# A change to a kernel

A Trainium2 kernel in Tile. Each change is traced through the code before it is run; then its result is given, and at the end why.

## The inputs

The reference program's inputs, by name, type and shape:

~~~text
x: float32 [4, 256, 56, 56]
L0_conv_w1: float32 [32, 256]
L0_conv_b1: float32 [32]
L0_conv_w2: float32 [32, 256]
L0_conv_b2: float32 [32]
L0_conv_w3: float32 [256, 256]
L0_conv_b3: float32 [256]
L0_conv_wp: float32 [2, 2]
L0_conv_bp: float32 [2]
L0_conv_bn1_g: float32 [34]
L0_conv_bn1_b: float32 [34]
L0_conv_bn1_m: float32 [34]
L0_conv_bn1_v: float32 [34]
L0_conv_cw1: float32 [32, 34]
L0_conv_bn2_g: float32 [32]
L0_conv_bn2_b: float32 [32]
L0_conv_bn2_m: float32 [32]
L0_conv_bn2_v: float32 [32]
L0_conv_cw2: float32 [32, 32]
L0_conv_cb2: float32 [32]
L1_attn_qkv_w: float32 [768, 256]
L1_attn_qkv_b: float32 [768]
L1_attn_proj_w: float32 [256, 256]
L1_attn_proj_b: float32 [256]
L1_ffn_attention_mask: float32 [8, 1, 1, 4096]
L1_ffn_wr: float32 [256, 1]
L1_ffn_br: float32 [1]
L1_ffn_w1: float32 [256, 1024]
L1_ffn_b1: float32 [1024]
L1_ffn_w2: float32 [1024, 256]
L1_ffn_b2: float32 [256]
~~~

## The kernel

This version passes the check below. Parts that the changes do not touch are left out, as marked.

~~~python
from contextlib import ExitStack
import concourse.bass as bass
import concourse.tile as tile
from concourse import mybir
from concourse._compat import with_exitstack
F32 = mybir.dt.float32
BF16 = mybir.dt.bfloat16
AF = mybir.ActivationFunctionType
ALU = mybir.AluOpType
AX = mybir.AxisListType
PSUM = bass.MemoryType.PSUM
DRAM = bass.MemoryType.DRAM
P = 128
NB = 4
C = 256
H = W = 56
HW = H * W
KS = 7
PAD = 3
KK = KS * KS
WP = W + 2 * PAD
REL = 32
SH = 8
BN_EPS = GN_EPS = 1e-5
LN_EPS = 1e-5
NH = 8
DH = 32
SCALE = DH**-0.5
# ... lines 29 to 31 left out
CH = 8 * W
NCH = HW // CH
NT = (HW + P - 1) // P
# ... lines 35 to 41 left out
COL = {name: i for i, name in enumerate(COLS)}
def view(t, offset, dims):
    return bass.AP(t.tensor, t.offset + offset, [list(t.ap[0])] + [list(d) for d in dims])
# ... lines 45 to 53 left out
ROW, COLUMN = 0, 1
SLOTS = (
# ... lines 56 to 61 left out
RB = 4
# ... lines 63 to 66 left out
def conv_layer(ctx: ExitStack, tc: tile.TileContext, d, xs: bass.AP):
    nc = tc.nc
    x = d["x"]
    const = ctx.enter_context(tc.tile_pool(name="conv_const", bufs=1))
    dram = ctx.enter_context(tc.tile_pool(name="conv_dram", bufs=1, space=DRAM))
# ... lines 72 to 93 left out
    same = const.tile([P, P], F32, name="same")
    nc.scalar.dma_start(same, d["same"])
    eps = const.tile([P, 1], F32, name="eps")
    nc.vector.memset(eps, GN_EPS)
    col = lambda name: par[:, COL[name] : COL[name] + 1]
# ... lines 99 to 105 left out
    prp = ctx.enter_context(tc.tile_pool(name="pre_psum", bufs=1, space=PSUM))
    with tc.tile_pool(name="pos", bufs=1) as pp:
# ... lines 108 to 112 left out
        for i in range(0, PLANE, CH):
# ... lines 114 to 118 left out
            pt = pp.tile([2, CH], F32, tag="pt", name=f"pt{i}", bufs=3)
# ... lines 120 to 124 left out
        for j in range(2):
# ... lines 126 to 129 left out
            for t, (ki, kj, way, taps) in enumerate(SLOTS):
                src = ppd[j, ki : ki + 1, kj : kj + 1]
# ... lines 132 to 141 left out
        nc.scalar.activation(cen, cen, AF.Relu, bias=tp1, scale=sp1)
# ... lines 143 to 148 left out
    sp = ctx.enter_context(tc.tile_pool(name="pre_small", bufs=2))
    stp = ctx.enter_context(tc.tile_pool(name="stag", bufs=1))
    ap = ctx.enter_context(tc.tile_pool(name="a12", bufs=3))
    x3p = ctx.enter_context(tc.tile_pool(name="x3", bufs=2))
# ... lines 153 to 157 left out
    mm = ctx.enter_context(tc.tile_pool(name="mm", bufs=2, space=PSUM))
    accp = ctx.enter_context(tc.tile_pool(name="acc", bufs=2, space=PSUM))
    zp = ctx.enter_context(tc.tile_pool(name="z", bufs=1, space=PSUM))
    ve, te, se, sy = (
        InOrder(tc, e) for e in (nc.vector, nc.tensor, nc.scalar, nc.sync)
    )
    blocks = [(n, b) for n in range(NB) for b in range(H // RB)]
    held = {}
    def statistics(n):
        xv = x[n].rearrange("(c p) f -> p c f", p=P)
        st = sp.tile([P, 2, NCH, 6], F32, tag="st", name=f"st{n}")
# ... lines 169 to 188 left out
        rs = sp.tile([P, 2], F32, tag="rs", name=f"rs{n}")
# ... lines 190 to 194 left out
    def planes(n, q):
        gm, rs = held["norm", n]
        f = slice(q * CH, (q + 1) * CH)
        at = f"{n}_{q}"
# ... lines 199 to 206 left out
        pt = prp.tile([P, 512], F32, tag="pre", name=f"p12_{at}")
# ... lines 208 to 219 left out
        for g in range(2):
            pt = prp.tile([P, 512], F32, tag="pre", name=f"p3_{at}_{g}")
# ... lines 222 to 232 left out
        rows = stag[:, :2].rearrange("p a h w -> p (a h) w")
# ... lines 234 to 237 left out
        for _ in range(3):
# ... lines 239 to 247 left out
        for of, to in places:
# ... lines 249 to 255 left out
    def shifted(n, b, c, w, which):
        for way, t, rows in ((COLUMN, c, RB + 2 * PAD), (ROW, w, RB)):
            for g in range(4):
                off = b * RB * WP + (g * WP if way == ROW else g)
# ... lines 260 to 269 left out
    def load_values(k):
        n, b = blocks[k]
        xc = x3p.tile([P, SH, RB + 2 * PAD, WP], F32, tag="xc", name=f"xc_{k}")
# ... lines 273 to 281 left out
    def load_relation(k):
# ... lines 283 to 287 left out
        src = a1d[n, :, b * FB4 : (b + 1) * FB4]
# ... lines 289 to 293 left out
    def relation(k):
# ... lines 295 to 298 left out
        for i, (a, z) in enumerate(GROUPS):
            m = z - a
            ki, kj, way, taps = SLOTS[a]
            pn = taps * REL
            pos = yp.tile([8, 4, FB4], F32, tag="pos", name=f"pos_{k}_{i}")
            sy.dma_start(pos[:, :m], posd[:, a:z, b * FB4 : (b + 1) * FB4])
            first = patch(ac, aw, a, 0)
# ... lines 306 to 318 left out
            p1 = mm.tile([P, 4, 256], F32, tag="mm", name=f"p1_{k}_{i}")
# ... lines 320 to 328 left out
            p2 = mm.tile([P, 4, 256], F32, tag="mm", name=f"p2_{k}_{i}")
# ... lines 330 to 334 left out
    def softmax(k):
# ... lines 336 to 351 left out
        for a, e in ((0, 7), (7, 10), (10, 13)):
            pn = SLOTS[a][3] * REL
# ... lines 354 to 360 left out
        for t in range(NS):
            pn = SLOTS[t][3] * REL
            te.matmul(
                z[:, 0, :FB4], same[:pn], lg[:pn, t], start=t == 0, stop=t == NS - 1,
                skip_group_check=True,
# ... lines 366 to 372 left out
    def values(k):
        xc, xw, xr = held["x", k]
        lg = held.pop(("lg", k))
        acc = accp.tile([P, 512], F32, tag="acc", name=f"acc_{k}")
        held["acc", k] = acc
        def add(t, pn, pr):
            for j in range(4):
                te.matmul(
                    acc[j * REL : (j + 1) * REL, : 2 * FB4], same[:pn, :REL],
                    pr[:pn, 2 * j : 2 * j + 2], start=t == 0, stop=t == NS - 1,
                    skip_group_check=True,
                )
        last = None
        for t in range(NS):
            pn = SLOTS[t][3] * REL
# ... lines 388 to 395 left out
            if last:
                add(*last)
            last = t, pn, pr
            yield
        add(*last)
    def finish(k):
        n, b = blocks[k]
        f = slice(b * FB4, (b + 1) * FB4)
        _, _, xr = held.pop(("x", k))
        acc, rz = held.pop(("acc", k)), held.pop(("rz", k))
        yield
        o = smp.tile([P, 2, FB4], F32, tag="o", name=f"o_{k}")
        ve.tensor_tensor(
            o, acc[:, : 2 * FB4].rearrange("p (s f) -> p s f", s=2),
            rz.unsqueeze(1).to_broadcast([P, 2, FB4]), ALU.mult,
        )
        nc.gpsimd.tensor_tensor(xr, xr, o, ALU.add)
        for _ in range(3):
            yield
        for j in range(4):
            sy.dma_start(quarters(xs, n, j)[:, :, f], xr[j * REL : (j + 1) * REL])
    def whole(steps):
        for _ in steps:
            pass
    whole(statistics(0))
    for q in range(NCH):
        whole(planes(0, q))
    nk = len(blocks)
    for k in range(-2, nk + 1):
# ... lines 425 to 430 left out
        steps = []
        for at, make in ((k, values), (k + 1, softmax), (k + 2, relation), (k - 1, finish)):
            if 0 <= at < nk:
                steps.append(make(at))
        n, b = divmod(k, H // RB)
        if 0 <= k < nk and n + 1 < NB:
            if b == 0:
                steps.append(statistics(n + 1))
            elif b <= NCH:
                steps.append(planes(n + 1, b - 1))
        while steps:
            steps = [s for s in steps if next(s, held) is not held]
class InOrder:
    def __init__(self, tc, engine):
        self.tc, self.engine = tc, engine
    def __getattr__(self, name):
        of = getattr(self.engine, name)
        return lambda *a, **k: self.tc.keep_in_program_order(of(*a, **k))
def layer_norm(nc, ps, pool, mean_w, eps, src, dst, n, width, at):
    p = ps.tile([P, 2, 512], F32, tag="mm", name=f"ln_p_{at}")
    for c in range(2):
        nc.tensor.matmul(p[:, 0, :n], mean_w, src[:, c], start=c == 0, stop=c == 1)
    xc = pool.tile([P, 2, width], F32, tag="ln_xc", name=f"ln_xc_{at}")
    nc.vector.tensor_tensor(
        xc[:, :, :n], src, p[:, 0:1, :n].to_broadcast([P, 2, n]), ALU.subtract
    )
    nc.scalar.activation(dst, xc[:, :, :n], AF.Square)
    for c in range(2):
        nc.tensor.matmul(p[:, 1, :n], mean_w, dst[:, c], start=c == 0, stop=c == 1)
    rs = pool.tile([P, 1, width], F32, tag="ln_rs", name=f"ln_rs_{at}")
    nc.scalar.activation(rs[:, 0, :n], p[:, 1, :n], AF.Sqrt, bias=eps)
    nc.vector.reciprocal(rs[:, 0, :n], rs[:, 0, :n])
    nc.vector.tensor_tensor(
        dst, xc[:, :, :n], rs[:, :, :n].to_broadcast([P, 2, n]), ALU.mult
    )
NP = DH * (DH - 1) // 2
NF = 512
FB = NF // P
LS = 2 * DH + 1
@with_exitstack
# ... lines 471 to 476 stand in the diff
    kp = ctx.enter_context(tc.tile_pool(name="k", bufs=2))
# ... lines 478 to 492 stand in the diff
    ident = const.tile([P, P], F32, name="aident")
    nc.sync.dma_start(ident, d["ident"])
    pairs = const.tile([P, NF], F32, name="pairs")
    nc.sync.dma_start(pairs, d["pairs"])
    pair_to = const.tile([P, FB + 1, P], F32, name="pair_to")
# ... lines 498 to 504 stand in the diff
    mean_w = const.tile([P, P], F32, name="amean")
    nc.vector.memset(mean_w, 1.0 / C)
    eps = const.tile([P, 1], F32, name="aeps")
    nc.vector.memset(eps, LN_EPS)
    NKV = 4
    vts, lss = [], []
    for i in range(NKV):
        v = const.tile([P, 2, 3, DH], F32, name=f"v{i}")
        nc.gpsimd.memset(v[:, :, 1], 1.0)
        ls = const.tile([P, 4, LS], F32, name=f"ls{i}")
        nc.gpsimd.memset(ls[:, :, 2 * DH :], 1.0)
# ... lines 516 to 733 stand in the diff
    const = ctx.enter_context(tc.tile_pool(name="ffn_const", bufs=1))
    tp = ctx.enter_context(tc.tile_pool(name="ft", bufs=2))
    up = ctx.enter_context(tc.tile_pool(name="u", bufs=2))
    rp = ctx.enter_context(tc.tile_pool(name="rank", bufs=2))
    lnp = ctx.enter_context(tc.tile_pool(name="ffn_ln", bufs=2))
    hp = ctx.enter_context(tc.tile_pool(name="h", bufs=2))
    cp = ctx.enter_context(tc.tile_pool(name="cmp", bufs=4))
    mm = ctx.enter_context(tc.tile_pool(name="ffn_mm", bufs=2, space=PSUM))
    ps1 = ctx.enter_context(tc.tile_pool(name="ffn_ps1", bufs=2, space=PSUM))
    ps2 = ctx.enter_context(tc.tile_pool(name="ffn_ps2", bufs=1, space=PSUM))
    par = const.tile([P, len(COLS)], F32, name="fpar")
    nc.sync.dma_start(par, d["par"])
    col = lambda name: par[:, COL[name] : COL[name] + 1]
    w1 = const.tile([P, 2, FF], F32, name="fw1")
    nc.sync.dma_start(w1, d["ffn_w1"].rearrange("(c p) o -> p c o", p=P))
    w2 = const.tile([P, FF // P, C], F32, name="fw2")
    nc.sync.dma_start(w2, d["ffn_w2"].rearrange("(c p) o -> p c o", p=P))
    ident = const.tile([P, P], F32, name="fident")
    nc.sync.dma_start(ident, d["ident"])
    later = const.tile([P, P], F32, name="later")
    nc.sync.dma_start(later, d["later"])
    mean_w = const.tile([P, P], F32, name="fmean")
    nc.vector.memset(mean_w, 1.0 / C)
    eps = const.tile([P, 1], F32, name="feps")
    nc.vector.memset(eps, LN_EPS)
    ones = const.tile([P, P], BF16, name="ones")
    nc.vector.memset(ones, 1.0)
    wr = const.tile([P, 2, P], F32, name="wr")
    for c in range(2):
        nc.vector.tensor_copy(wr[:, c], col(f"wr_{c}").to_broadcast([P, P]))
    full = HW // P
    for b in range(NB):
        t = tp.tile([P, 2, HW], F32, tag="t", name=f"ft{b}")
        u = up.tile([P, 2, HW], F32, tag="u", name=f"u{b}")
        wrow = rp.tile([P, HW], F32, tag="wrow", name=f"wrow{b}")
        for q in range(NCH):
            f = slice(q * CH, (q + 1) * CH)
            nc.sync.dma_start(t[:, :, f], ts[b, :, f].rearrange("(c p) f -> p c f", p=P))
        for q in range(NCH):
            f = slice(q * CH, (q + 1) * CH)
            at = f"f{b}_{q}"
            layer_norm(nc, mm, lnp, mean_w, eps, t[:, :, f], u[:, :, f], CH, CH, at)
# ... lines 776 to 778 left out
            nc.scalar.activation(wrow[:, f], p[:, :CH], AF.Identity, bias=col("br"))
            nc.gpsimd.tensor_tensor(t[:, :, f], t[:, :, f], u[:, :, f], ALU.add)
        wcol = rp.tile([P, NT], F32, tag="wcol", name=f"wcol{b}")
        for m in range(0, full, 8):
            e = min(full, m + 8)
            diag = rp.tile([P, 8, P], F32, tag="diag", name=f"diag{b}_{m}", bufs=1)
            nc.vector.tensor_tensor(
                diag[:, : e - m], wrow[:, m * P : e * P].rearrange("p (t f) -> p t f", f=P),
                ident.unsqueeze(1).to_broadcast([P, e - m, P]), ALU.mult,
            )
            nc.vector.tensor_reduce(wcol[:, m:e], diag[:, : e - m], AX.X, ALU.add)
        if full < NT:
            n = HW - full * P
            last = rp.tile([P, 8, P], F32, tag="diag", name=f"last{b}", bufs=1)
            nc.vector.tensor_tensor(
                last[:n, 0, :n], wrow[:n, full * P :], ident[:n, :n], ALU.mult
            )
            nc.vector.tensor_reduce(wcol[:n, full:], last[:n, 0, :n], AX.X, ALU.add)
        for q in range(NCH):
            f0, f1 = q * CH, (q + 1) * CH
            at = f"{b}_{q}"
            pr = ps1.tile([P, 512], F32, tag="ps1", name=f"pr_{at}")
            for m in range(NT):
                m0 = m * P
                mn = min(P, HW - m0)
                before = cp.tile([P, CH], BF16, tag="cmp", name=f"cmp_{at}_{m}")
                wj = wcol[:mn, m : m + 1]
                a, z = min(max(m0, f0), f1), min(max(m0 + mn, f0), f1)
                if f0 < a:
                    nc.vector.tensor_scalar(
                        before[:mn, : a - f0], wrow[:mn, f0:a], wj, None, ALU.is_lt
                    )
                if z < f1:
                    nc.vector.tensor_scalar(
                        before[:mn, z - f0 :], wrow[:mn, z:f1], wj, None, ALU.is_le
                    )
                if a < z:
                    eq = cp.tile([P, P], BF16, tag="eq", name=f"eq_{at}_{m}")
                    nc.vector.scalar_tensor_tensor(
                        eq[:mn, : z - a], wrow[:mn, a:z], wj, later[:mn, a - m0 : z - m0],
                        ALU.is_le, ALU.mult,
                    )
                    nc.vector.scalar_tensor_tensor(
                        before[:mn, a - f0 : z - f0], wrow[:mn, a:z], wj, eq[:mn, : z - a],
                        ALU.is_lt, ALU.max,
                    )
                nc.tensor.matmul(
                    pr[:, :CH], ones[:mn], before[:mn], start=m == 0, stop=m == NT - 1
                )
            mw = cp.tile([P, CH], F32, tag="mw", name=f"mw_{at}", bufs=2)
            nc.vector.scalar_tensor_tensor(
                mw, pr[:, :CH], float(TOPK), wrow[:, f0:f1], ALU.is_lt, ALU.mult
            )
            h = hp.tile([P, FF // P, CH], F32, tag="h", name=f"h_{at}")
            for k in range(0, FF // P, 2):
                p = mm.tile([P, 2, 512], F32, tag="mm", name=f"ph_{at}_{k}")
                for i in range(2):
# ... lines 836 to 840 left out
                    nc.scalar.activation(
                        h[:, k + i], p[:, i, :CH], AF.Gelu_apprx_tanh, bias=col(f"fb1_{k + i}")
# ... lines 843 to 845 left out
            for c in range(2):
# ... lines 847 to 849 left out
                        start=k == 0, stop=k == FF // P - 1,
                    )
                nc.vector.scalar_tensor_tensor(
                    y[:, c], p[:, c, :CH], col(f"fb2_{c}"), mw, ALU.add, ALU.mult
                )
            nc.vector.tensor_tensor(y, y, t[:, :, f0:f1], ALU.add)
            nc.sync.dma_start(out[b, :, f0:f1].rearrange("(c p) f -> p c f", p=P), y)
def tile_hybrid(tc: tile.TileContext, d, out: bass.AP):
    with tc.tile_pool(name="scratch", bufs=1, space=DRAM) as dram:
        xs = dram.tile([NB, C, HW], F32, name="xs")
        ts = dram.tile([NB, C, HW], F32, name="ts")
        conv_layer(tc, d, xs)
        attn_layer(tc, d, xs, ts)
        ffn_layer(tc, d, ts, out)
def pair_constants():
    import numpy as np
    i, j = np.triu_indices(DH, 1)
    n = np.arange(NP)
    eye = np.eye(DH, dtype=np.float32)
    pairs = np.zeros((DH, NF), np.float32)
    pairs[i, n] = pairs[j, n] = 1
    to_sq = np.zeros((NF, DH), np.float32)
    to_sq[n, i] = to_sq[n, j] = -0.5
    pair_to = np.zeros((FB + 1, P, P), np.float32)
    pair_to[:FB] = np.tile(to_sq.reshape(FB, P, DH), (1, 1, 4))
    pair_to[FB] = 0.5 * np.eye(P, dtype=np.float32)
    rest_to = np.zeros((LS, NF + 2 * P), np.float32)
    rest_to[:DH, :NF] = -0.5 * pairs
    rest_to[2 * DH, NP] = CSHIFT * CSHIFT
    rest_to[:DH, NF : NF + P] = np.tile(0.5 + DH / 2 * eye, (1, 4))
# ... lines 880 to 886 stand in the diff
        "pair_to": pair_to.transpose(1, 0, 2),
        "rest_to": rest_to,
        "unit": unit,
        "own": own,
    }
def layouts(inputs):
    import numpy as np
    f = lambda k: np.asarray(inputs[k])
    c = lambda k: f(f"L0_conv_{k}")
    rep = lambda a: np.tile(a, NB)
    cols = {}
    for k in "gbmv":
        cols[f"bn1_{k}"] = rep(c(f"bn1_{k}")[:REL])
        cols[f"bn2_{k}"] = rep(c(f"bn2_{k}"))
    cols["b1"], cols["b2"], cols["cb2"] = rep(c("b1")), rep(c("b2")), rep(c("cb2"))
    def halves(name, a, n=2):
        for i in range(n):
            cols[f"{name}_{i}"] = a[i * P : (i + 1) * P]
    halves("b3", c("b3").reshape(REL, SH).T.reshape(-1))
    halves("q", f("L1_attn_qkv_b")[:C])
    halves("k", f("L1_attn_qkv_b")[C : 2 * C])
    halves("pb", f("L1_attn_proj_b"))
    halves("fb1", f("L1_ffn_b1"), 8)
    halves("fb2", f("L1_ffn_b2"))
    cols["br"] = np.tile(f("L1_ffn_br"), P)
    halves("wr", f("L1_ffn_wr")[:, 0])
    def diag(w):
        out = np.zeros((P, P), np.float32)
        for n in range(NB):
            out[n * REL : (n + 1) * REL, n * REL : (n + 1) * REL] = w.T
        return out
    def reflected(n):
        lin = np.linspace(-1.0, 1.0, n, dtype=np.float32)
        return np.pad(lin, PAD, mode="reflect")
    g = np.arange(P) // (C // 32)
    cw1 = c("cw1")
    return {
        "x": f("x").reshape(NB, C, HW),
        "par": np.stack([cols[k] for k in COLS], axis=1),
        "par_pos": np.repeat(
            np.stack([c(f"bn1_{k}")[REL:] for k in "gbmv"], axis=1), 4 * NS, axis=0
        ),
        "ident": np.eye(P, dtype=np.float32),
        "turn": np.stack([np.roll(np.eye(P, dtype=np.float32), r, axis=0) for r in (64, 32)], 1),
        "same": np.tile(np.eye(REL, dtype=np.float32), (4, 4)),
        "gavg": (g[:, None] == g[None, :]).astype(np.float32) / np.float32(C // 32),
        "later": (np.arange(P)[None, :] > np.arange(P)[:, None]).astype(np.float32),
        "loc": np.stack(
            [
                np.broadcast_to(reflected(W)[None, :], (WP, WP)),
                np.broadcast_to(reflected(H)[:, None], (WP, WP)),
            ]
        ).reshape(2, WP * WP),
        "wpT": c("wp").T,
        "bp": c("bp")[:, None],
        "w12T": np.concatenate([c("w1"), c("w2")]).T,
        "w3T": c("w3").reshape(REL, SH, C).transpose(1, 0, 2).reshape(C, C).T,
        "cw1_diag": diag(cw1[:, :REL]),
        "cw1_pos": np.einsum("gh,oj->gjho", np.eye(4), cw1[:, REL:]).reshape(8, P)
        .astype(np.float32),
        "cw2_diag": diag(c("cw2")),
# ... lines 948 to 954 stand in the diff
def kernel(**inputs):
    import numpy as np
    import concourse.bacc as bacc
    from concourse.bass_utils import run_bass_kernel_spmd
    nc = bacc.Bacc("TRN2", target_bir_lowering=False, num_devices=1)
    arrays, d = {}, {}
    for name, a in layouts(inputs).items():
        a = np.ascontiguousarray(a)
        arrays[f"in_{name}"] = a
        d[name] = nc.dram_tensor(
            f"in_{name}", a.shape, mybir.dt.from_np(a.dtype), kind="ExternalInput"
        ).ap()
    out = nc.dram_tensor("out", (NB, C, HW), F32, kind="ExternalOutput").ap()
    with tile.TileContext(nc) as tc:
        tile_hybrid(tc, d, out)
    r = run_bass_kernel_spmd(nc, [arrays], core_ids=[0])
    return r.results[0]["out"].reshape(NB, C, H, W)
~~~

## The check

Each version is built for the chip and then run in the instruction-level simulator with its race detector on. The run must end, and the outputs must be finite and agree with the reference within bounds. A version can fail by a data race, a semaphore race, a deadlock, NaN or inf, wrong values, a read of memory that it has not written, or a refusal by the build. The simulator fills memory that was never written with NaN and refuses most reads of bytes that still belong to an earlier tile. Tile gives a tile its slot at its first write; tiles of one tag take their slots in the order in which the code first writes them, while other ready work may be reordered; a deadlock over slots is found when the kernel is built. The race detector takes semaphore waits and drains, with what follows from them, as order. Queue order serves between TensorE's matmuls and transposes, except in the row-tile case below; on another engine it does not order a compute instruction's write after an earlier compute instruction's read, whatever the distance. It also counts as data races, when nothing orders them, two engines on one PSUM bank and 32-partition quadrant, reads included; two matmuls from different row tiles of one tiling mode into one bank and quadrant; and two Pool instructions in which different Q7 cores both read or both write the same 16 partitions, the cores being counted from each operand's start partition. A wait on an engine's compute instruction covers its earlier compute instructions. Most reads of SBUF or PSUM bytes last written under another tensor's name are refused, padding included.

## Change 1, to the kernel above

~~~diff
--- before.py
+++ after.py
@@ -471,6 +471,7 @@
 def attn_layer(ctx: ExitStack, tc: tile.TileContext, d, xs: bass.AP, ts: bass.AP):
     nc = tc.nc
     const = ctx.enter_context(tc.tile_pool(name="attn_const", bufs=1))
+    dram = ctx.enter_context(tc.tile_pool(name="attn_dram", bufs=3, space=DRAM))
     tp = ctx.enter_context(tc.tile_pool(name="t", bufs=3))
     xnp = ctx.enter_context(tc.tile_pool(name="xn", bufs=2))
     lnp = ctx.enter_context(tc.tile_pool(name="attn_ln", bufs=2))
@@ -478,15 +479,20 @@
     php = ctx.enter_context(tc.tile_pool(name="phi", bufs=4))
     cp = ctx.enter_context(tc.tile_pool(name="coef", bufs=2))
     stp = ctx.enter_context(tc.tile_pool(name="sums", bufs=1))
+    qp = ctx.enter_context(tc.tile_pool(name="q", bufs=2))
     outp = ctx.enter_context(tc.tile_pool(name="attn_out", bufs=2))
     mm = ctx.enter_context(tc.tile_pool(name="attn_mm", bufs=2, space=PSUM))
-    accp = ctx.enter_context(tc.tile_pool(name="attn_acc", bufs=2, space=PSUM))
+    accp = ctx.enter_context(tc.tile_pool(name="attn_acc", bufs=1, space=PSUM))
+    sm = ctx.enter_context(tc.tile_pool(name="attn_sm", bufs=1, space=PSUM))
+    ve, te, se, sy = (
+        InOrder(tc, e) for e in (nc.vector, nc.tensor, nc.scalar, nc.sync)
+    )
     par = const.tile([P, len(COLS)], F32, name="apar")
     nc.sync.dma_start(par, d["par"])
     col = lambda name: par[:, COL[name] : COL[name] + 1]
     wqkv = const.tile([P, 2, 3 * C], F32, name="wqkv")
     nc.sync.dma_start(wqkv, d["qkv_wT"].rearrange("(c p) o -> p c o", p=P))
-    wo = const.tile([P, 2, C], F32, name="wo")
+    wo = const.tile([P, 4, C], F32, name="wo")
     nc.sync.dma_start(wo, d["proj_wT"].rearrange("(c p) o -> p c o", p=P))
     kvb = const.tile([P, 2, C], F32, name="kvb")
     nc.sync.dma_start(kvb, d["kv_b"].unsqueeze(0).to_broadcast([P, 2, C]))
@@ -498,7 +504,7 @@
     nc.sync.dma_start(pair_to, d["pair_to"])
     rest_to = const.tile([LS, NF + 2 * P], F32, name="rest_to")
     nc.sync.dma_start(rest_to, d["rest_to"])
-    own = const.tile([P, 4, DH], F32, name="own")
+    own = const.tile([P, 4, 2, DH], F32, name="own")
     nc.sync.dma_start(own, d["own"])
     unit = const.tile([P, 2], F32, name="unit")
     nc.sync.dma_start(unit, d["unit"])
@@ -516,218 +522,328 @@
         vts.append(v)
         lss.append(ls)
     QB = 512
-    nkv = 0
-    for b in range(NB):
-        xn = xnp.tile([P, 2, HW], F32, tag="xn", name=f"xn_{b}")
-        for q in range(0, HW, QB):
+    TILES = [(k, i) for k in range(FB) for i in range(2)]
+    xns, held = {}, {}
+    def load(b, q, tag):
+        t = tp.tile([P, 2, CH], F32, tag=tag, name=f"{tag}{b}_{q}")
+        sy.dma_start(
+            t, xs[b, :, q * CH : (q + 1) * CH].rearrange("(c p) f -> p c f", p=P)
+        )
+        return t
+    def inverse(tile_, rows, n, at):
+        m = len(rows) * n
+        pn = P if m % P == 0 else 112
+        w = m // pn
+        r = lnp.tile([P, w], F32, tag=f"inv{w}", name=f"inv_{at}")
+        for i, row in enumerate(rows):
+            part = pn // len(rows)
+            sy.dma_start(r[i * part : (i + 1) * part], view(row, 0, [[w, part], [1, w]]))
+        for _ in range(4):
+            yield
+        ve.reciprocal(r[:pn], r[:pn])
+        flat = dram.tile([len(rows), n], F32, tag=f"flat{w}", name=f"flat_{at}")
+        sy.dma_start(flat.rearrange("r (a w) -> (r a) w", w=w), r[:pn])
+        for i in range(len(rows)):
+            part = P // len(rows)
+            sy.dma_start(
+                tile_[i * part : (i + 1) * part], flat[i : i + 1].to_broadcast([part, n])
+            )
+        for _ in range(5):
+            yield
+    def normalise(b, q):
+        t = load(b, q, "t")
+        for _ in range(3):
+            yield
+        p = sm.tile([P, 512], F32, tag="sm", name=f"mean_{b}_{q}")
+        for c in range(2):
+            te.matmul(p[:, :CH], mean_w, t[:, c], start=c == 0, stop=c == 1)
+        yield
+        xc = lnp.tile([P, 2, CH], F32, tag="xc", name=f"xc_{b}_{q}")
+        ve.tensor_tensor(xc, t, p[:, :CH].unsqueeze(1).to_broadcast([P, 2, CH]), ALU.subtract)
+        sq = lnp.tile([P, 2, CH], F32, tag="sq", name=f"sq_{b}_{q}", bufs=1)
+        se.activation(sq, xc, AF.Square)
+        yield
+        yield
+        p = sm.tile([P, 512], F32, tag="sm", name=f"var_{b}_{q}")
+        for c in range(2):
+            te.matmul(p[:DH, :CH], mean_w[:, :DH], sq[:, c], start=c == 0, stop=c == 1)
+        yield
+        dev = lnp.tile([1, CH], F32, tag="dev", name=f"dev_{b}_{q}")
+        se.activation(dev, p[:1, :CH], AF.Sqrt, bias=eps[:1])
+        yield
+        rs = lnp.tile([P, CH], F32, tag="rs", name=f"rs_{b}_{q}")
+        yield from inverse(rs, [dev], CH, f"ln{b}_{q}")
+        ve.tensor_tensor(
+            xns[b][:, :, q * CH : (q + 1) * CH], xc,
+            rs.unsqueeze(1).to_broadcast([P, 2, CH]), ALU.mult,
+        )
+    def keys(b, g):
+        xn = xns[b]
+        accs = accp.tile([P, 2, 512], F32, tag="acc", name=f"accs_{b}_{g}")
+        accq = accp.tile([P, 2, 256], F32, tag="accq", name=f"accq_{b}_{g}")
+        held["sums", b, g] = accs, accq
+        kts = {}
+        def channels(q):
             n = min(QB, HW - q)
-            t = tp.tile([P, 2, QB], F32, tag="t", name=f"t{b}_{q}")
-            nc.sync.dma_start(
-                t[:, :, :n], xs[b, :, q : q + n].rearrange("(c p) f -> p c f", p=P)
-            )
-            layer_norm(
-                nc, mm, lnp, mean_w, eps, t[:, :, :n], xn[:, :, q : q + n], n, QB, f"{b}_{q}"
-            )
-        coef, coefd = [], []
+            p = sm.tile([P, 512], F32, tag="sm", name=f"pk_{b}_{g}_{q}")
+            for c in range(2):
+                te.matmul(
+                    p[:, :n], wqkv[:, c, C + g * P : C + (g + 1) * P], xn[:, c, q : q + n],
+                    start=c == 0, stop=c == 1,
+                )
+            kts[q] = kp.tile([P, QB], F32, tag="kT", name=f"kT_{b}_{g}_{q}")
+            ve.tensor_scalar(kts[q][:, :n], p[:, :n], col(f"k_{g}"), None, ALU.add)
+        def tokens(m):
+            m0 = m * P
+            mn = min(P, HW - m0)
+            v, ls = vts[m % NKV], lss[m % NKV]
+            p = sm.tile([P, 512], F32, tag="sm", name=f"pv_{b}_{g}_{m}")
+            for c in range(2):
+                te.matmul(
+                    p[:mn, : 2 * P], xn[:, c, m0 : m0 + mn],
+                    wqkv[:, c, C:].rearrange("p (i o) -> p i o", i=2)[:, :, g * P : (g + 1) * P],
+                    start=c == 0, stop=c == 1,
+                )
+            ve.tensor_tensor(
+                ls[:mn, :, DH : 2 * DH],
+                p[:mn, :P].rearrange("p (h e) -> p h e", e=DH),
+                kvb[:mn, 0, g * P : (g + 1) * P].rearrange("p (h e) -> p h e", e=DH),
+                ALU.add,
+            )
+            ve.tensor_tensor(
+                v[:mn, :, 0::2],
+                p[:mn, P : 2 * P].rearrange("p (h i e) -> p h i e", i=2, e=DH),
+                kvb[:mn, 1, g * P : (g + 1) * P].rearrange("p (h i e) -> p h i e", i=2, e=DH),
+                ALU.add,
+            )
+            nc.gpsimd.tensor_tensor(
+                ls[:mn, :, :DH], ls[:mn, :, DH : 2 * DH], ls[:mn, :, DH : 2 * DH], ALU.mult
+            )
+        def features(m, i):
+            m0 = m * P
+            mn = min(P, HW - m0)
+            q = m0 // QB * QB
+            p = mm.tile([P, 2, 512], F32, tag="mm", name=f"pf{i}_{b}_{g}_{m}")
+            for j in range(2):
+                r = slice((2 * i + j) * DH, (2 * i + j + 1) * DH)
+                te.matmul(
+                    p[:mn, j, :NP], kts[q][r, m0 - q : m0 - q + mn], pairs[r, :NP],
+                    start=True, stop=True,
+                )
+            phi = php.tile([P, 2, 512], F32, tag="phi", name=f"phi{i}_{b}_{g}_{m}")
+            se.activation(phi[:mn, :, :NP], p[:mn, :, :NP], AF.Square)
+            return phi
+        def add(m, i, phi):
+            mn = min(P, HW - m * P)
+            v, ls = vts[m % NKV], lss[m % NKV]
+            first, last = m == 0, m == NT - 1
+            vj = [v[:mn, i, j : j + 2].rearrange("p i e -> p (i e)") for j in range(2)]
+            half = [slice(j * 2 * DH, (j + 1) * 2 * DH) for j in range(2)]
+            for j in range(2):
+                te.matmul(accs[half[j], i, :NP], vj[j], phi[:mn, j, :NP], start=first, stop=last)
+            for j in range(2):
+                te.matmul(
+                    accq[half[j], i, :LS], vj[j], ls[:mn, 2 * i + j], start=first, stop=last
+                )
+        channels(0)
+        tokens(0)
+        yield
+        tokens(1)
+        waiting = []
+        for m in range(NT):
+            for i in range(2):
+                waiting.append((m, i, features(m, i)))
+                if i == 0 and m + 2 < NT:
+                    tokens(m + 2)
+                if i == 1 and m % 4 == 2 and (m + 2) * P < HW:
+                    channels((m + 2) * P)
+                if len(waiting) > 2:
+                    add(*waiting.pop(0))
+                yield
+        for w in waiting:
+            add(*w)
+    def coefficients(b, g):
+        at = f"{b}_{g}"
+        accs, accq = held.pop(("sums", b, g))
+        st = stp.tile([P, 2, NF + P], F32, tag="st", name=f"st_{at}")
+        for i in range(2):
+            ve.tensor_copy(st[:, i, :NP], accs[:, i, :NP])
+        ve.tensor_copy(st[:, :, NF : NF + LS], accq[:, :, :LS])
+        yield
+        yield
+        sums = stp.tile([P, FB + 1, 4, 2, DH], F32, tag="sums", name=f"sums_{at}")
+        def spread(k0, k1, kn, p):
+            for k in range(k0, k1):
+                for i in range(2):
+                    te.transpose(
+                        p[:kn, (k - k0) * 256 + i * P : (k - k0) * 256 + (i + 1) * P],
+                        st[:, i, k * P : k * P + kn], ident,
+                    )
+            for j in range(2):
+                for w in range(2):
+                    s = view(p, j * 64 + (w ^ j) * DH, [[256, k1 - k0], [P, 2], [1, DH]])
+                    ve.tensor_copy(sums[:kn, k0:k1, j::2, w], s[:kn])
+        for k0, k1, kn in ((0, 2, P), (2, 3, P), (3, 4, NP - 3 * P), (4, 5, LS)):
+            spread(k0, k1, kn, sm.tile([P, 512], F32, tag="sm", name=f"pt{k0}_{at}"))
+            yield
+        sf = sums.rearrange("p k h w e -> p k (h w e)")
+        cf = cp.tile([P, FB, 4, 2, DH], F32, tag="cf", name=f"cf_{at}")
+        cff = cf.rearrange("p k h w e -> p k (h w e)")
+        kns = (P, P, P, NP - 3 * P)
+        for k in range(0, FB, 2):
+            p = sm.tile([P, 2, 256], F32, tag="sm", name=f"pc{k}_{at}")
+            for i in range(2):
+                kn = kns[k + i]
+                te.matmul(p[:, i], pair_to[:kn, FB], sf[:kn, k + i], start=True, stop=False)
+                te.matmul(
+                    p[:, i], rest_to[:, (k + i) * P : (k + i + 1) * P], sf[:LS, FB],
+                    start=False, stop=True,
+                )
+            ve.tensor_copy(cff[:, k : k + 2], p)
+            yield
+        p = sm.tile([P, 2, 256], F32, tag="sm", name=f"pd_{at}")
+        for k in range(FB):
+            te.matmul(p[:, 0], pair_to[: kns[k], k], sf[: kns[k], k], start=k == 0, stop=False)
+        te.matmul(p[:, 0], rest_to[:, NF : NF + P], sf[:LS, FB], start=False, stop=True)
+        te.matmul(p[:, 1], rest_to[:, NF + P :], sf[:LS, FB], start=True, stop=True)
+        cd = cp.tile([P, 2, 4, 2, DH], F32, tag="cd", name=f"cd_{at}")
+        ve.tensor_tensor(
+            cd.rearrange("p i h w e -> p i (h w e)"), p,
+            own.rearrange("p h w e -> p (h w e)").unsqueeze(1).to_broadcast([P, 2, 256]),
+            ALU.mult,
+        )
+        held["coef", b, g] = cf, cd
+        yield
+    def project(b, q):
+        f = slice(q * CH, (q + 1) * CH)
+        qT = qp.tile([P, 2, CH], F32, tag="qT", name=f"qT_{b}_{q}")
+        q2 = qp.tile([P, 2, CH], F32, tag="q2", name=f"q2_{b}_{q}")
+        held["q", b, q] = qT, q2
         for g in range(2):
-            accs = accp.tile([P, 2, 512], F32, tag="acc", name=f"accs_{b}_{g}")
-            accq = accp.tile([P, 2, 512], F32, tag="acc", name=f"accq_{b}_{g}")
-            for q in range(0, HW, QB):
-                n = min(QB, HW - q)
-                at = f"{b}_{g}_{q}"
-                p = mm.tile([P, 2, 512], F32, tag="mm", name=f"pk_{at}")
-                for c in range(2):
-                    nc.tensor.matmul(
-                        p[:, 0, :n], wqkv[:, c, C + g * P : C + (g + 1) * P], xn[:, c, q : q + n],
-                        start=c == 0, stop=c == 1,
+            p = sm.tile([P, 512], F32, tag="sm", name=f"pq{g}_{b}_{q}")
+            for c in range(2):
+                te.matmul(
+                    p[:, :CH], wqkv[:, c, g * P : (g + 1) * P], xns[b][:, c, f],
+                    start=c == 0, stop=c == 1,
+                )
+            ve.tensor_scalar(qT[:, g], p[:, :CH], col(f"q_{g}"), SCALE, ALU.add, ALU.mult)
+            nc.gpsimd.tensor_tensor(q2[:, g], qT[:, g], qT[:, g], ALU.mult)
+            yield
+    def queries(b):
+        waiting = []
+        def add(b, q, g, k, i, phi):
+            cf, cd = held["coef", b, g]
+            if (k, i) == TILES[0]:
+                held["acc"] = accp.tile([P, 2, 512], F32, tag="acc", name=f"acc_{b}_{q}_{g}")
+            acc = held["acc"]
+            for j in range(2):
+                te.matmul(
+                    acc[j * 2 * DH : (j + 1) * 2 * DH, i, :CH],
+                    cf[:, k, 2 * i + j].rearrange("p w e -> p (w e)"), phi[:, j, :CH],
+                    start=k == 0, stop=False, skip_group_check=True,
+                )
+            if k < FB - 1:
+                return
+            r = slice(2 * i * DH, 2 * (i + 1) * DH)
+            for s, src in enumerate(held["q", b, q][::-1]):
+                te.matmul(
+                    acc[:, i, :CH],
+                    cd[r, s, 2 * i : 2 * i + 2].rearrange("p h w e -> p (h w e)"), src[r, g],
+                    start=False, stop=s == 1, skip_group_check=True,
+                )
+            if i == 0:
+                held["av", b, q, g] = outp.tile(
+                    [P, 2, CH], F32, tag="av", name=f"av_{b}_{q}_{g}", bufs=3
+                )
+            av = held["av", b, q, g]
+            ve.tensor_copy(av[:, i], acc[:, i, :CH])
+            if i == 1:
+                later.append(divide(b, q, g))
+        for q in range(NCH):
+            for g in range(2):
+                for k, i in TILES:
+                    p = mm.tile([P, 2, 512], F32, tag="mm", name=f"pg{k}{i}_{b}_{q}_{g}")
+                    qT = held["q", b, q][0]
+                    for j in range(2):
+                        r = slice((2 * i + j) * DH, (2 * i + j + 1) * DH)
+                        te.matmul(
+                            p[:, j, :CH], pairs[r, k * P : (k + 1) * P], qT[r, g],
+                            start=True, stop=True,
+                        )
+                    phi = php.tile([P, 2, 512], F32, tag="phi", name=f"ph{k}{i}_{b}_{q}_{g}")
+                    se.activation(
+                        phi[:, :, :CH], p[:, :, :CH], AF.Square,
+                        bias=unit[:, int(k == FB - 1) : int(k == FB - 1) + 1],
                     )
-                kT = kp.tile([P, QB], F32, tag="kT", name=f"kT_{at}")
-                nc.vector.tensor_scalar(kT[:, :n], p[:, 0, :n], col(f"k_{g}"), None, ALU.add)
-                for m0 in range(q, q + n, P):
-                    mn = min(P, HW - m0)
-                    at = f"{b}_{g}_{m0}"
-                    first, last = m0 == 0, m0 + P >= HW
-                    v, ls = vts[nkv % NKV], lss[nkv % NKV]
-                    nkv += 1
-                    p = mm.tile([P, 2, 512], F32, tag="mm", name=f"pv_{at}")
-                    for c in range(2):
-                        nc.tensor.matmul(
-                            p[:mn, 0, : 2 * P], xn[:, c, m0 : m0 + mn],
-                            wqkv[:, c, C:].rearrange("p (i o) -> p i o", i=2)[
-                                :, :, g * P : (g + 1) * P
-                            ],
-                            start=c == 0, stop=c == 1,
-                        )
-                    nc.vector.tensor_tensor(
-                        ls[:mn, :, DH : 2 * DH],
-                        p[:mn, 0, :P].rearrange("p (h e) -> p h e", e=DH),
-                        kvb[:mn, 0, g * P : (g + 1) * P].rearrange("p (h e) -> p h e", e=DH),
-                        ALU.add,
+                    waiting.append((b, q, g, k, i, phi))
+                    if len(waiting) > 2:
+                        add(*waiting.pop(0))
+                    yield
+                    if g == 0 and (k, i) == (0, 0) and q + 1 < NCH:
+                        later.append(project(b, q + 1))
+                    if g == 0 and (k, i) == (1, 1) and b + 1 < NB:
+                        later.append(normalise(b + 1, q))
+        for w in waiting:
+            add(*w)
+    def divide(b, q, g):
+        av = held.pop(("av", b, q, g))
+        rec = outp.tile([P, 2, CH], F32, tag="rec", name=f"rec_{b}_{q}_{g}")
+        yield from inverse(
+            rec.rearrange("p i f -> p (i f)"),
+            [av[(2 * j + 1) * DH : (2 * j + 1) * DH + 1].rearrange("p i f -> p (i f)")
+             for j in range(2)],
+            2 * CH, f"{b}_{q}_{g}",
+        )
+        ve.tensor_tensor(av, av, rec, ALU.mult)
+        if g == 0:
+            held["o", b, q] = av
+            return
+        yield
+        both = held.pop(("o", b, q)), av
+        t = load(b, q, "tr")
+        y = outp.tile([P, 2, CH], F32, tag="y", name=f"y_{b}_{q}")
+        for c in range(2):
+            p = sm.tile([P, 512], F32, tag="sm", name=f"po{c}_{b}_{q}")
+            for g in range(2):
+                for i in range(2):
+                    te.matmul(
+                        p[:, :CH], wo[:, 2 * g + i, c * P : (c + 1) * P], both[g][:, i],
+                        start=g + i == 0, stop=g + i == 2,
                     )
-                    nc.vector.tensor_tensor(
-                        v[:mn, :, 0::2],
-                        p[:mn, 0, P : 2 * P].rearrange("p (h i e) -> p h i e", i=2, e=DH),
-                        kvb[:mn, 1, g * P : (g + 1) * P].rearrange(
-                            "p (h i e) -> p h i e", i=2, e=DH
-                        ),
-                        ALU.add,
-                    )
-                    nc.gpsimd.tensor_tensor(
-                        ls[:mn, :, :DH], ls[:mn, :, DH : 2 * DH], ls[:mn, :, DH : 2 * DH],
-                        ALU.mult,
-                    )
-                    for i in range(2):
-                        p = mm.tile([P, 2, 512], F32, tag="mm", name=f"pf{i}_{at}")
-                        for j in range(2):
-                            r = slice((2 * i + j) * DH, (2 * i + j + 1) * DH)
-                            nc.tensor.matmul(
-                                p[:mn, j, :NP], kT[r, m0 - q : m0 - q + mn], pairs[r, :NP],
-                                start=True, stop=True,
-                            )
-                        phi = php.tile([P, 2, 512], F32, tag="phi", name=f"phi{i}_{at}")
-                        nc.scalar.activation(phi[:mn, :, :NP], p[:mn, :, :NP], AF.Square)
-                        for j in range(2):
-                            o = slice(j * 2 * DH, (j + 1) * 2 * DH)
-                            vj = v[:mn, i, j : j + 2].rearrange("p i e -> p (i e)")
-                            nc.tensor.matmul(
-                                accs[o, i, :NP], vj, phi[:mn, j, :NP], start=first, stop=last
-                            )
-                            nc.tensor.matmul(
-                                accq[o, i, :LS], vj, ls[:mn, 2 * i + j], start=first, stop=last
-                            )
-            at = f"{b}_{g}"
-            st = stp.tile([P, 2, NF + P], F32, tag="st", name=f"st_{at}")
-            nc.vector.tensor_copy(st[:, :, :NP], accs[:, :, :NP])
-            nc.vector.tensor_copy(st[:, :, NF : NF + LS], accq[:, :, :LS])
-            sums = stp.tile([P, FB + 1, 2, 4, DH], F32, tag="sums", name=f"sums_{at}")
-            p0 = mm.tile([P, 2, 512], F32, tag="mm", name=f"pt0_{at}")
-            p1 = mm.tile([P, 2, 512], F32, tag="mm", name=f"pt1_{at}")
-            tr = [p0[:, k // 2, (k % 2) * 256 : (k % 2 + 1) * 256] for k in range(FB)]
-            tr.append(p1[:, 0, :256])
-            for k in range(FB + 1):
-                kn = (P, P, P, NP - 3 * P, LS)[k]
-                for i in range(2):
-                    nc.tensor.transpose(
-                        tr[k][:kn, i * P : (i + 1) * P], st[:, i, k * P : k * P + kn], ident
-                    )
-            for k0, k1, kn, src in ((0, 3, P, p0), (3, 4, NP - 3 * P, p0), (4, 5, LS, p1)):
-                off = 0 if src is p1 else k0 * 256
-                for j in range(2):
-                    for w in range(2):
-                        s = view(
-                            src, off + j * 64 + (w ^ j) * DH, [[256, k1 - k0], [P, 2], [1, DH]]
-                        )[:kn]
-                        nc.vector.tensor_copy(sums[:kn, k0:k1, w, j::2], s)
-            sf = sums.rearrange("p k w h e -> p k (w h e)")
-            pc = mm.tile([P, 2, 512], F32, tag="mm", name=f"pc_{at}")
-            pd = mm.tile([P, 2, 512], F32, tag="mm", name=f"pd_{at}")
-            for k in range(FB):
-                kn = (P, P, P, NP - 3 * P)[k]
-                o = pc[:, k // 2, (k % 2) * 256 : (k % 2 + 1) * 256]
-                nc.tensor.matmul(o, pair_to[:kn, FB], sf[:kn, k], start=True, stop=False)
-                nc.tensor.matmul(
-                    o, rest_to[:, k * P : (k + 1) * P], sf[:LS, FB], start=False, stop=True
-                )
-            for k in range(FB):
-                kn = (P, P, P, NP - 3 * P)[k]
-                nc.tensor.matmul(
-                    pd[:, 0, :256], pair_to[:kn, k], sf[:kn, k], start=k == 0, stop=False
-                )
-            nc.tensor.matmul(
-                pd[:, 0, :256], rest_to[:, NF : NF + P], sf[:LS, FB], start=False, stop=True
-            )
-            nc.tensor.matmul(
-                pd[:, 1, :256], rest_to[:, NF + P :], sf[:LS, FB], start=True, stop=True
-            )
-            cf = cp.tile([P, FB, 2, 4, DH], F32, tag="cf", name=f"cf_{at}")
-            nc.vector.tensor_copy(
-                cf.rearrange("p (i k) w h e -> p i (k w h e)", i=2), pc
-            )
-            cd = cp.tile([P, 2, 2, 4, DH], F32, tag="cd", name=f"cd_{at}")
-            for i in range(2):
-                nc.vector.tensor_tensor(
-                    cd[:, i].rearrange("p w h e -> p w (h e)"),
-                    pd[:, i, :256].rearrange("p (w o) -> p w o", w=2),
-                    own.rearrange("p h e -> p (h e)").unsqueeze(1).to_broadcast([P, 2, P]),
-                    ALU.mult,
-                )
-            coef.append(cf)
-            coefd.append(cd)
-        for q in range(NCH):
-            f = slice(q * CH, (q + 1) * CH)
-            oT = outp.tile([P, 2, CH], F32, tag="oT", name=f"oT_{b}_{q}")
-            t = tp.tile([P, 2, QB], F32, tag="t", name=f"tr{b}_{q}")
-            nc.sync.dma_start(t[:, :, :CH], xs[b, :, f].rearrange("(c p) f -> p c f", p=P))
-            qT = outp.tile([P, 2, CH], F32, tag="qT", name=f"qT_{b}_{q}")
-            q2 = outp.tile([P, 2, CH], F32, tag="q2", name=f"q2_{b}_{q}")
-            p = mm.tile([P, 2, 512], F32, tag="mm", name=f"pq_{b}_{q}")
-            for g in range(2):
-                for c in range(2):
-                    nc.tensor.matmul(
-                        p[:, g, :CH], wqkv[:, c, g * P : (g + 1) * P], xn[:, c, f],
-                        start=c == 0, stop=c == 1,
-                    )
-            for g in range(2):
-                nc.vector.tensor_scalar(
-                    qT[:, g], p[:, g, :CH], col(f"q_{g}"), SCALE, ALU.add, ALU.mult
-                )
-            nc.gpsimd.tensor_tensor(q2, qT, qT, ALU.mult)
-            for g in range(2):
-                at = f"{b}_{q}_{g}"
-                cf, cd = coef[g], coefd[g]
-                acc = accp.tile([P, 2, 512], F32, tag="acc", name=f"acc_{at}")
-                num, den = acc[:, 0, :CH], acc[:, 1, :CH]
-                for i, src in enumerate((q2, qT)):
-                    nc.tensor.matmul(
-                        num, cd[:, i, 0].rearrange("p h e -> p (h e)"), src[:, g],
-                        start=i == 0, stop=False, skip_group_check=True,
-                    )
-                    for h in range(2):
-                        nc.tensor.matmul(
-                            den[(1 - h) * 64 : (2 - h) * 64],
-                            cd[:, i, 1, 2 * h : 2 * h + 2].rearrange("p h e -> p (h e)"),
-                            src[:, g], start=i == 0, stop=False, skip_group_check=True,
-                        )
-                for k in range(FB):
-                    for i in range(2):
-                        p = mm.tile([P, 2, 512], F32, tag="mm", name=f"pg{k}{i}_{at}")
-                        for j in range(2):
-                            r = slice((2 * i + j) * DH, (2 * i + j + 1) * DH)
-                            nc.tensor.matmul(
-                                p[:, j, :CH], pairs[r, k * P : (k + 1) * P], qT[r, g],
-                                start=True, stop=True,
-                            )
-                        phi = php.tile([P, 2, 512], F32, tag="phi", name=f"ph{k}{i}_{at}")
-                        nc.scalar.activation(
-                            phi[:, :, :CH], p[:, :, :CH], AF.Square,
-                            bias=unit[:, int(k == FB - 1) : int(k == FB - 1) + 1],
-                        )
-                        for w in range(2):
-                            for j in range(2):
-                                h = 2 * i + j
-                                o = (h + 2 * w) % 4 * DH
-                                nc.tensor.matmul(
-                                    acc[o : o + DH, w, :CH], cf[:, k, w, h], phi[:, j, :CH],
-                                    start=False, stop=k == FB - 1, skip_group_check=True,
-                                )
-                rec = outp.tile([P, CH], F32, tag="rec", name=f"rec_{at}")
-                nc.vector.reciprocal(rec, den)
-                for i in range(2):
-                    o, r = slice(64 * i, 64 * i + 64), slice(64 - 64 * i, 128 - 64 * i)
-                    nc.vector.tensor_tensor(oT[o, g], num[o], rec[r], ALU.mult)
-            p = mm.tile([P, 2, 512], F32, tag="mm", name=f"po_{b}_{q}")
-            for c in range(2):
-                for g in range(2):
-                    nc.tensor.matmul(
-                        p[:, c, :CH], wo[:, g, c * P : (c + 1) * P], oT[:, g],
-                        start=g == 0, stop=g == 1,
-                    )
-            y = outp.tile([P, 2, CH], F32, tag="y", name=f"y_{b}_{q}")
-            for c in range(2):
-                nc.vector.scalar_tensor_tensor(
-                    y[:, c], p[:, c, :CH], col(f"pb_{c}"), t[:, c, :CH], ALU.add, ALU.add
-                )
-            nc.sync.dma_start(ts[b, :, f].rearrange("(c p) f -> p c f", p=P), y)
+            yield
+            ve.scalar_tensor_tensor(
+                y[:, c], p[:, :CH], col(f"pb_{c}"), t[:, c], ALU.add, ALU.add
+            )
+        yield
+        sy.dma_start(ts[b, :, q * CH : (q + 1) * CH].rearrange("(c p) f -> p c f", p=P), y)
+    later = []
+    def aside():
+        later[:] = [s for s in later if next(s, held) is not held]
+    def run(steps):
+        for _ in steps:
+            aside()
+    for b in range(NB + 1):
+        if b < NB:
+            xns[b] = xnp.tile([P, 2, HW], F32, tag="xn", name=f"xn_{b}")
+        if b == 0:
+            for q in range(NCH):
+                later.append(normalise(0, q))
+                for _ in range(9):
+                    aside()
+            while later:
+                aside()
+            continue
+        run(keys(b - 1, 0))
+        later.append(coefficients(b - 1, 0))
+        aside()
+        run(keys(b - 1, 1))
+        later.append(coefficients(b - 1, 1))
+        later.append(project(b - 1, 0))
+        for _ in range(2):
+            aside()
+        run(queries(b - 1))
+    while later:
+        aside()
 @with_exitstack
 def ffn_layer(ctx: ExitStack, tc: tile.TileContext, d, ts: bass.AP, out: bass.AP):
     nc = tc.nc
@@ -880,7 +996,7 @@
     rest_to[DH : 2 * DH, NF + P :] = np.tile(2 * CSHIFT * eye, (1, 4))
     unit = np.zeros((P, 2), np.float32)
     unit[NP % P, 1] = 1
-    own = np.zeros((P, 4, DH), np.float32)
+    own = np.zeros((P, 4, 2, DH), np.float32)
     own[np.arange(P), np.arange(P) // DH] = 1
     return {
         "pairs": np.tile(pairs, (4, 1)),
@@ -948,7 +1064,9 @@
         "qkv_wT": f("L1_attn_qkv_w").T,
         "kv_b": f("L1_attn_qkv_b")[C:].reshape(2, C),
         **pair_constants(),
-        "proj_wT": f("L1_attn_proj_w").T,
+        "proj_wT": np.pad(
+            f("L1_attn_proj_w").T.reshape(NH, DH, C), ((0, 0), (0, DH), (0, 0))
+        ).reshape(2 * C, C),
         "ffn_w1": f("L1_ffn_w1"),
         "ffn_w2": f("L1_ffn_w2"),
     }
~~~

### Trace

1. The hunks in order.
 - Pools: `attn_dram` (3) and `q` (2) are new. `attn_acc` goes from 2 to 1 buffer, and `attn_sm` has 1 PSUM buffer. The wrappers `ve, te, se, sy` keep program order.
 - Constants: `wo` becomes [P,4,C] and `own` becomes [P,4,2,DH].
 - Attention body: the straight loops become the generators `normalise`, `keys`, `coefficients`, `project`, `queries` and `divide`, interleaved through `later`. `accq` becomes [P,2,256].
 - Reciprocals pass through `inverse` and a DRAM tile `flat`.
 - Host: `own` is reshaped and `proj_wT` is padded to 512 rows.

2. PSUM space. `mm` is 2 x 2 banks = 4, `acc` is 2, `accq` is 2*256*4 = 2048 bytes = 1, and `sm` is 1. The sum is 8 banks of 8, so it fits.

3. Shapes in `inverse`. For layer norm m = 448, pn = 112 and w = 4; `r[:112]` is written before `reciprocal(r[:pn])`. For `divide` m = 1792, pn = 128, w = 14 and each row fills 64 partitions. `flat` is stored and then broadcast, under its own name. Every byte read has a writer.

4. Are the heads laid out consistently? `vj` is (v, ones) for j=0 and (ones, v) for j=1. `spread` selects `(w ^ j) * DH`, so w=0 is always the numerator. The query output has numerator rows at 64j and denominators at 64j+32. `divide` reads row `(2*j+1)*DH`. In `wo`, each head has 32 real rows and 32 zero rows. This agrees.

5. Does `queries` read `held["coef", b, 1]` before it is stored? `coefficients` stores it on its 9th `next`. Two calls to `aside()` precede `queries`, and the first g=1 `add` is in body 10 (from 0), after 12 asides. It is there. `project(b-1,0)` fills both groups in its two early asides.

6. Do row tiles meet in one bank? Feature matmuls with different `r` go to `p[:, j]`, two banks. The `cd` matmuls use rows 0:64 for bank i=0 and rows 64:128 for bank i=1. No bank is shared.

7. `accq` holds i=0 (columns 0..64) and i=1 (columns 256..320) in one bank. For m=0, `add(0,0)` writes i=0 with `start=True`, then `add(0,1)` writes i=1 with `start=True` on the same quadrants. The Trainium skill's PSUM page says that such a start clears the written-bits of the whole 2 KiB bank on those quadrants. `add(1,0)` then has `start=False` on cleared bits and overwrites. The first 128 tokens of heads 0, 1 are lost from the linear sums. This is a real value fault, if execution gets that far.

8. The single `sm` slot is used by generators that yield while holding it. Which holds cross another use? `normalise` issues `mean_` and reads it one `next` later; it issues `var_` and also reads that one `next` later. `divide` issues `po0`, then `yield`, then `ve.scalar_tensor_tensor(y[:, c], p...)`.

9. Prologue. Each `normalise` gets 9 asides before the next joins; it uses `sm` on calls 4 and 7 with readers on 5 and 8. The following ones are offset by 9, so holds do not overlap.

10. Middle of `queries`. With ticks counted from 0 for each q, `project` uses `sm` on ticks 1 and 2. `normalise` starts at tick 4: mean at 7, var at 10, with the var reader at 11. `divide(b,q-1,1)` starts at tick 1: its 11th call, `po0`, falls on tick 11. In the list `divide` stands before `normalise`, so `te` for `po0` waits for `se.activation(dev...)` issued later. That activation needs only the earlier `var_` matmul. Scalar work before it reads `pg` tiles written by earlier tensor instructions, so no cycle forms here.

11. End of `queries(0)`. The final `for w in waiting: add(*w)` runs after its last yield and appends `divide(0,6,1)`. No aside follows, since the generator ends. The loop goes to b=2 and `run(keys(1,0))`.

12. Count the two together. The first `next` of `keys` does `channels(0)`, `tokens(0)`, then tick 1. Afterwards trip (m,i) is followed by tick 2+2m+i. `divide` calls 1 to 4 yield in the first loop of `inverse`; call 5 issues the reciprocal, and 5 to 9 yield. Call 10 issues `ve.tensor_tensor(av, av, rec...)` and yields. Call 11 issues `load` and the four `po0` matmuls into `sm`, then yields. Call 12 issues the vector reader of `po0`.

13. What does `keys` issue between ticks 11 and 12? Tick 12 = 2+2*5+0, so the trip is m=5, i=0. There `if i == 0 and m + 2 < NT: tokens(m + 2)` holds (7 < 25). `tokens(7)` takes `p = sm.tile(... name=f"pv_...")`, writes it with `te.matmul`, and reads it with two `ve.tensor_tensor` calls.

14. Follow the waits. The `pv_1_0_7` matmul needs the only `sm` slot, held by `po0_0_6` until its last accessor, `ve.scalar_tensor_tensor` of call 12. That instruction is wrapped by `ve`, as are the two `tokens(7)` additions issued before it, so it stays behind them. Those additions need the `pv_1_0_7` matmul. The cycle is pv matmul -> release of po0 -> vector reader of po0 -> vector additions of tokens(7) -> pv matmul.

15. Can reordering break it? Both vector sides pass through `keep_in_program_order`. `po0` is written before `pv_1_0_7` in the code, and tiles of tag `sm` take their slot in that order. With `bufs=1` no second slot exists. Nothing in the printed lines opens the cycle.

16. Remaining places. `xns[1]` columns from 2688 get their last write at call 18 of `normalise(1,6)`, about tick 6 of `keys(1,0)`; `channels(2560)` is issued in trip m=18, i=1, far later. `av` with 3 buffers is reused about 3 ticks after the `po1` matmuls are issued. Neither adds a fault.

17. Weighing. Two faults stand: the shared `accq` bank, which would give wrong values or trip a group check, and the slot cycle on `sm`. The cycle is certain under the pinned order and is met while the kernel is built, before any value is computed. The forecast is a deadlock over the `sm` slot at the start of the second image's keys.

Verdict before the run: it deadlocks (chance of passing: 4 in 100).

### Result

The version deadlocked.

~~~text
DeadlockException: Deadlock detected!
Tile pv_1_0_7_16527 (needed by I-16528, InstMatmult from kernel.py::448) is waiting for a slot of tag 'sm' of pool 'attn_sm' (bufs=1); all of that tag's slots are held by po0_0_6_16517.
If the tiles on a line above must be live at the same time, raise bufs= for their tag or give some of them another tag.
  line 1086, in kernel: with tile.TileContext(nc) as tc:
~~~

## Trying a fix

Steps 12 to 14 found this: `po0_0_6` holds the one `sm` slot over the `yield` that change 1 put in `divide`, while `pv_1_0_7` asks for it. Reading `po` before yielding cures both copies. Step 7's `accq` fault is mended too: one bit-clearing start per bank.

~~~diff
--- before.py
+++ after.py
@@ -644,5 +644,6 @@
             for j in range(2):
                 te.matmul(
-                    accq[half[j], i, :LS], vj[j], ls[:mn, 2 * i + j], start=first, stop=last
+                    accq[half[j], i, :LS], vj[j], ls[:mn, 2 * i + j],
+                    start=first and i == 0, stop=last, skip_group_check=True,
                 )
         channels(0)
@@ -811,5 +812,4 @@
                         start=g + i == 0, stop=g + i == 2,
                     )
-            yield
             ve.scalar_tensor_tensor(
                 y[:, c], p[:, :CH], col(f"pb_{c}"), t[:, c], ALU.add, ALU.add
~~~

With each `po` read in the call that writes it, `keys` finds no hold in its way. The holds left, `mean_` at ticks 7 to 8 and `var_` at 10 to 11, meet no vector cycle. In `accq`, i=0 clears both halves first, so i=1 overwrites clear bits. PSUM stays at 8 banks. The main risk is a value fault or race that the build never reached; the interleaved `accq` sums carry the group flag `queries` already uses. Chance of passing: 77 in 100.

The patched version passed the check.

The run confirms that with both edits no slot cycle is left and the values hold, in the check and not on a chip. The patch cures the cycle. It gives up the overlap across that `yield` in `divide`. The `accq` edit leaves not one clearing start per bank but two, for `j` = 0 and `j` = 1 at `i == 0`, each on its own two quadrants. It was not tested alone, and `skip_group_check=True` leaves those sums to the value comparison. `mean_` and `var_` in `normalise` are still held across a `yield`; they passed, but rest on the tick offsets.

## Why change 1 failed

The rule comes from the check's text: tiles of one tag take slots in code order, and `attn_sm` has `bufs=1`, so a slot's reader must not stand behind instructions that need the next tile. Before the change the straight loops wrote and read each `po` tile without another user between, and `attn_mm` had two buffers.

For `accq`, the Trainium skill's PSUM page rules: a start clears written-bits over the whole bank on its quadrants. Formerly each `i` had its own bank.

On a chip. The build stops while the instructions are being ordered, so no program exists and nothing reaches a chip.

The trace in hindsight. The verdict of a deadlock was right. Steps 12 to 14 decided it, and they hold.

Step 7's second fault, two `start=True` groups in the single `accq` bank, was never run by itself: the first build stopped before any value was computed, and the patched version mends both faults at once. It follows from the code and the Trainium skill's page on PSUM. Step 17's possible group-check refusal was a guess and is also not run.

To carry over. When straight loops become interleaved generators sharing a tag, list every `yield` between a tile's write and its last reader. Then check, including where one phase's leftover generator runs into the next phase, whether enough other users of the tag come between to need the held slot, and whether the last reader must then wait, by engine order or for data, for anything that needs their tiles. With `bufs=1` a single other user is enough.
